# A change to a kernel

A Trainium2 kernel in raw Bass for eight cores. Each change is traced through the code before it is run; then its result is given, and at the end why.

## The inputs

The reference program's inputs, by name, type and shape, before any split over the cores:

~~~text
L0_attn_hidden_states: float32 [1, 1024, 256]
L0_attn_W_qkvz: float32 [256, 12288]
L0_attn_W_ba: float32 [256, 64]
L0_attn_conv_w: float32 [8192, 4]
L0_attn_dt_bias: float32 [32]
L0_attn_A_log: float32 [32]
L0_attn_norm_weight: float32 [128]
L0_attn_W_out: float32 [4096, 256]
L0_ffn_w_router: float32 [256, 16]
L0_ffn_we1: float32 [16, 256, 128]
L0_ffn_we3: float32 [16, 256, 128]
L0_ffn_we2: float32 [16, 128, 256]
L0_ffn_ws1: float32 [256, 512]
L0_ffn_ws3: float32 [256, 512]
L0_ffn_ws2: float32 [512, 256]
L0_c: float32 [1, 256]
L0_wmod: float32 [256, 1536]
~~~

## The kernel

This version passes the check below. Parts that the changes do not touch are left out, as marked.

~~~python
import numpy as np
import concourse.bass as bass
from concourse import mybir
from contextlib import ExitStack
F32 = mybir.dt.float32
F32R = mybir.dt.float32r
ALU = mybir.AluOpType
ACT = mybir.ActivationFunctionType
AX = mybir.AxisListType
CORES = 8
T, D = 1024, 256
C = 128
NC = T // C
OWN = NC - 1
KT = D // 128
NP = 16
NH = 2 * NP
PW = 768
QCOL, KCOL, VCOL, ZCOL = 0, 128, 256, 512
TAPS = 4
QT = C + TAPS - 1
NE, NS, TOPK = 16, 4, 4
NT = NE + NS
HB = 64
BB = 16
QB = 2 * BB
NB = C // BB
UG = 8
NU = 2 * NC
SLOTS = 100
PE_SLOTS = {
# ... lines 32 to 48 left out
ACT_SLOTS = {
# ... lines 50 to 65 left out
DVE_SLOTS = {
# ... lines 67 to 82 left out
POOL_SLOTS = {
# ... lines 84 to 87 left out
SP_SLOTS = {
# ... lines 89 to 94 left out
FIRST = ("gate_rows", "decays_turned", "products_turned", "exps", "decay", "gates", "residual_gates", "softplus", "beta",
         "products", "tables")
def order(slots):
    parts = [(n * SLOTS + at, n, i, name, j) for n in range(NP) for i, (name, ats) in enumerate(slots.items())
             if "@" not in name and (n == 0 or name not in FIRST)
             for j, at in enumerate(slots.get(f"{name}@{n}", ats))]
    return [(n, name, j) for _, n, _, name, j in sorted(parts)]
def history(j):
    return [u for u in range(4 * j, 4 * j + 4) if u % NC != OWN]
A_PARTS, I_PARTS = ("k", "v0", "nk", "kk", "v1", "qz", "kq", "vt"), ("y0", "kt", "u0", "y1", "u1", "z0", "zt", "t1", "g", "xo")
A_BANKS, I_BANKS = 2, 3
NORM = 54
C_ID = 0
C_MASK = C_ID + 4 * 128
C_ONE = C_MASK + QB
C_N = C_ONE + 1
class Count:
    def __init__(self, sem, per):
        self.sem, self.per, self.passed = sem, per, {}
    def need(self, eng, n, k):
        value = n * self.per + k
        if value > self.passed.get(eng, 0):
            eng.wait_ge(self.sem, value)
            self.passed[eng] = value
def adaln_block(nc, x, valid, w_qkvz, w_ba, conv_w, dt_bias, a_log, norm_w, w_out, w_router, we1, we3, we2,
                ws1, ws3, ws2, c_in, wmod, consts, d_alpha, d_last, d_blocks, d_inverses, out):
    ctx = ExitStack()
    with ctx:
        def sb(name, shape, dtype=F32):
            return ctx.enter_context(nc.sbuf_tensor(name, shape, dtype))
        def sem(name):
            return ctx.enter_context(nc.semaphore(name))
        def counted(name, per):
            return Count(sem(name), per)
        cst = sb("cst", [128, C_N])
        h_hi, h_lo = sb("h_hi", [128, KT, T], F32R), sb("h_lo", [128, KT, T], F32R)
        h_own = sb("h_own", [128, KT, QT])
        w_hi, w_lo = sb("w_hi", [128, KT, 3 * 128], F32R), sb("w_lo", [128, KT, 3 * 128], F32R)
# ... lines 133 to 144 left out
        sq_k = sb("sq_k", [128, NC, C])
        lt = sb("lt", [128, NU, C])
        am = [sb(f"am{i}", [128, NU, C]) for i in range(2)]
        amq = [sb(f"amq{i}", [128, 2, C]) for i in range(3)]
        km = sb("km", [128, NU, C])
        vp = [sb(f"vp{i}", [128, NC, 2, C]) for i in range(2)]
        nt = [sb(f"nt{i}", [128, BB, BB]) for i in range(2)]
        xg = [sb(f"xg{i}", [128, BB, BB]) for i in range(2)]
        pg = sb("pg", [128, BB, BB])
        xd = sb("xd", [128, NU, QB])
        xt = sb("xt", [128, NU, HB])
        xc = sb("xc", [128, NU, QB])
        yc = sb("yc", [128, NU, HB])
        xf = sb("xf", [128, NU, C])
        xo = sb("xo", [128, 2, C])
        gk = [sb(f"gk{i}", [128, NU, C]) for i in range(2)]
        st = sb("st", [128, 2, C])
        rr = sb("rr", [128, 2, C])
        uu = sb("uu", [128, 2, C])
        o1 = sb("o1", [128, 2, C])
        o2 = sb("o2", [128, 2, C])
        ogt = sb("ogt", [128, 2, C])
        tab = sb("tab", [128, NP, 3, 2, NC])
        nk = [sb(f"nk{i}", [128, 5, NC]) for i in range(3)]
        sj = sb("sj", [128, 2, NC])
        wl = [sb(f"wl{i}", [128, 2, NC]) for i in range(2)]
        half = sb("half", [128, 2, NC])
        ss = sb("ss", [128, 4, 2])
        nw = sb("nw", [128, 1])
        sm = sb("sm", [128, 128])
        modc = sb("modc", [128, 8])
        shift = sb("shift", [128, KT, NC])
        vld = sb("vld", [128, NC])
        gate = sb("gate", [128, 2, D])
        acc = sb("acc", [128, D])
        acc2 = kT[2][:, 0:2, :].rearrange("p a b -> p (a b)")
        x_own = kT[2][:, 2:4, :].rearrange("p a b -> p (a b)")
        bank = [ctx.enter_context(nc.psum_tensor(f"bank{i}", [128, 512], F32)) for i in range(8)]
        A_RING, I_RING, STEP, OB = bank[0:2], bank[2:5], bank[5:7], bank[7]
        ident = cst[:, C_ID:C_ID + 128]
        ones = cst[:, C_ONE:C_ONE + 1]
        def bc(ap, shape):
            return ap.broadcast_to(shape)
        flags = {}
        def flag(name):
            if name not in flags:
                flags[name] = sem(name)
            return flags[name]
        steps = {}
        def link(eng, name, ins):
            steps[name] = steps.get(name, 0) + 1
            ins.then_inc(flag(name), 1)
            eng.wait_ge(flag(name), steps[name])
        w_in = [counted(f"w_loaded{i}", 16) for i in range(2)]
        cw_in = [counted(f"taps_loaded{i}", 48) for i in range(2)]
        wo_in = [counted(f"wout_loaded{i}", 16) for i in range(3)]
        al_in = counted("decays_loaded", 16)
        split = counted("weights_split", 1)
        hi_ready = counted("weights_rounded", 1)
        full = {part: counted(f"{part}_filled", len(PE_SLOTS[part])) for part in A_PARTS + I_PARTS}
        k_copied, v0_copied, v1_copied = (counted(f"{w}_copied", 2) for w in ("keys", "first_values", "second_values"))
        qz_done = counted("query_and_gate_copied", 1)
        k_tap = counted("key_tap_added", 2)
        v_tap = [counted(f"value_tap_added{h}", 2) for h in range(2)]
        q_tap = counted("query_tap_added", 2)
        k_conv, q_conv, v_conv = (counted("key_conv", 1), counted("query_conv", 1),
                                  [counted(f"value_conv{h}", 1) for h in range(2)])
        k_silu, q_silu = counted("key_silu", 1), counted("query_silu", 1)
        v_silu = [counted(f"value_silu{h}", 1) for h in range(2)]
        sqk_ready, sqq_ready = counted("key_squares", 1), counted("query_squares", 1)
        nk_ready, nq_ready = counted("key_norms", 1), counted("query_norm", 1)
        inv_norm = counted("inverse_norms_ready", 1)
        sj_ready = counted("key_factors_ready", 1)
        wl_ready = counted("key_scales_ready", 1)
        rs_ready = counted("roots_ready", 2)
        lt_ready = counted("decay_products_ready", 4)
        kk_copied = counted("key_products_scaled", 4)
        am_ready = counted("triangles_ready", 2)
        amq_ready = counted("query_products_ready", 1)
        km_done = counted("keys_scaled", 4)
        vp_done = counted("values_scaled", 4)
        blocks_stored, blocks_in = counted("blocks_in_dram", 16 * NB), counted("blocks_loaded", 16)
        base = counted("substitution_steps", 2 * (BB - 1))
        inverses_stored, xd_in = counted("inverses_in_dram", 16), counted("inverses_placed", 16 * NB)
        turned = counted("blocks_turned", 2)
        yc_ready, xc_added, xt_turned, xf_copied = (counted(w, 2) for w in (
            "level0_product", "level0_added", "level0_turned", "level0_copied"))
        y1_done, p_done = counted("level1_product", 2), counted("level1_added", 2)
        z0_done, zt_done, t1_done = (counted(w, 1) for w in ("first_last_product", "both_last_products", "second_added"))
        g_done, xo_done = counted("g_copied", 4), counted("own_inverse_turned", 1)
        ks_full, r_ready = counted("key_state_full", 2 * OWN), counted("r_ready", 2 * OWN)
        gr_full, st_ready = counted("state_step_full", 2 * OWN), counted("state_ready", 2 * OWN)
        qs_full, pu_full, pu_copied = (counted(w, 1) for w in ("query_state_full", "query_u_full", "query_u_copied"))
        o1_ready, o2_ready, og_full, ogt_ready, wo_full, acc_done = (counted(w, 1) for w in (
            "o1_ready", "o2_ready", "o_turned", "o_turned_copied", "out_full", "out_added"))
        acc_half = counted("first_half_added", 1)
        ss_ready, f_step = counted("square_sums", 2), counted("scale_steps", 3)
        drained = {"k": k_copied, "v0": v0_copied, "nk": nk_ready, "kk": kk_copied, "v1": v1_copied, "qz": qz_done,
                   "kq": amq_ready, "vt": vp_done, "y0": yc_ready, "kt": km_done, "u0": xc_added, "y1": y1_done,
                   "u1": p_done, "z0": z0_done, "zt": zt_done, "t1": t1_done, "g": g_done, "xo": xo_done}
        banks, before = {}, {}
        for parts, ring in ((A_PARTS, A_RING), (I_PARTS, I_RING)):
            fills = [fill for fill in order(PE_SLOTS) if fill[1] in parts]
            for i, fill in enumerate(fills):
                banks[fill] = ring[i % len(ring)]
                before[fill] = fills[i - len(ring)] if i >= len(ring) else None
        def bank_of(n, part, j):
            return banks[n, part, j]
# ... lines 253 to 255 left out
        x_v = x.rearrange("(c p) d -> p c d", p=128)
        al_v = d_alpha.rearrange("(g h) c t -> g (h c) t", h=2)
        xs = vT[:, :, :].rearrange("p a (b d) -> p (a b) d", d=D)
        am_flat = [a[:, :, :].rearrange("p u c -> p (u c)") for a in am]
        wmod_sb = am_flat[0][:, 0:KT * 4 * D].rearrange("p (k m) -> p k m", k=KT)
        wgate_sb = am_flat[1][:, 0:KT * 2 * D].rearrange("p (k m) -> p k m", k=KT)
        pre = xt[:, :, :].rearrange("p a b -> p (a b)").rearrange("p (a b) -> p a b", b=128)
        hT = vp[1][:, :, :, :].rearrange("p c a b -> p (c a b)").rearrange("p (k t) -> p k t", k=KT)
        wba_sb = pre[:, 0, :].rearrange("p (k m) -> p k m", k=KT)
        dtb, alg = pre[:, 1, 0:NH], pre[:, 1, NH:2 * NH]
# ... lines 266 to 278 left out
        def flat(t):
            return t[:, :, :].rearrange("p a b -> p (a b)")
        BAB, MODB, GATEB = bank[4], bank[5], bank[6]
        e_w1 = [t.rearrange("p (e k h) -> p e k h", k=KT, h=128) for t in (
            xpad[0][:, 0:T], xpad[1][:, 0:T], flat(lt)[:, 0:T], flat(lt)[:, T:2 * T])]
        e_w3 = [t.rearrange("p (e k h) -> p e k h", k=KT, h=128) for t in (
            flat(km)[:, 0:T], flat(km)[:, T:2 * T], xpad[2][:, 0:T], cacc[1][:, 0:T])]
# ... lines 286 to 290 left out
        HE, QE = NE // 2, NE // 4
        def expert(t):
            if t < NE:
                return e_w1[t // QE][:, t % QE], e_w3[t // QE][:, t % QE], e_w2[t // HE][:, t % HE]
            return s_w1[:, t - NE], s_w3[:, t - NE], s_w2[:, t - NE]
        x2 = o1[:, :, :].rearrange("p a b -> p (a b)")
        h2 = rr
        gT = kT[0][:, 0:4, :]
        sg = kT[0][:, 4:8, :]
        lg = kT[1][:, 0, 0:NE]
        pv = kT[1][:, 1, 0:NE + TOPK]
        rep = kT[1][:, 2, 0:NE + TOPK]
        top = kT[1][:, 3, 0:8]
        cwt = kT[1][:, 4, 0:NT]
        row = kT[1][:, 5, 0:1]
        block = ctx.enter_context(nc.Block())
        @block.sync
        def _(sp):
            sp.dma_start(xs, x_v).then_inc(flag("x_loaded"), 16)
            sp.dma_start(cT, c_in.rearrange("a (k p) -> p (a k)", p=128), allow_slow_non_contiguous=True).then_inc(
                flag("c_loaded"), 16)
            wm_v = wmod.rearrange("(k p) (a m) -> p k a m", p=128, m=D)
            for i, slot in enumerate((0, 1, 3, 4)):
                sp.dma_start(wmod_sb[:, :, i * D:(i + 1) * D], wm_v[:, :, slot, :]).then_inc(flag("wmod_loaded"), 16)
            sp.dma_start(cst[:, :], consts).then_inc(flag("consts_loaded"), 16)
            sp.dma_start(vld[:, :], valid).then_inc(flag("valid_loaded"), 16)
            sp.dma_start(wba_sb, w_ba.rearrange("(k p) m -> p k m", p=128)).then_inc(flag("wba_loaded"), 16)
            sp.dma_start(dtb, bc(dt_bias.unsqueeze(0), [128, NH])).then_inc(flag("gates_loaded"), 16)
            sp.dma_start(alg, bc(a_log.unsqueeze(0), [128, NH])).then_inc(flag("gates_loaded"), 16)
            for i, slot in enumerate((2, 5)):
                sp.dma_start(wgate_sb[:, :, i * D:(i + 1) * D], wm_v[:, :, slot, :]).then_inc(flag("wgate_loaded"), 16)
            sp.dma_start(nw[:, :], norm_w.unsqueeze(1)).then_inc(flag("nw_loaded"), 16)
            def weights(n):
                par = n % 2
                split.need(sp, n - 2, 1)
                full["qz"].need(sp, n - 2, 1)
                sp.dma_start(wq[par][:, :, :], w_v[:, :, n * PW:(n + 1) * PW]).then_inc(w_in[par].sem, 16)
                k_conv.need(sp, n - 2, 1)
                q_conv.need(sp, n - 2, 1)
                v_conv[0].need(sp, n - 2, 1)
                v_conv[1].need(sp, n - 2, 1)
                sp.dma_start(cw[par][:, 0:1, :], cw_v[:, NP + n:NP + n + 1, :]).then_inc(cw_in[par].sem, 16)
                sp.dma_start(cw[par][:, 1:2, :], cw_v[:, n:n + 1, :]).then_inc(cw_in[par].sem, 16)
                sp.dma_start(cw[par][:, 2:4, :], cw_v[:, 2 * (NP + n):2 * (NP + n) + 2, :]).then_inc(cw_in[par].sem, 16)
            def decays(n):
                am_ready.need(sp, n - 1, 2)
                wl_ready.need(sp, n - 1, 1)
                amq_ready.need(sp, n - 1, 1)
                sp.dma_start(lt[:, :, :], bc(al_v[n:n + 1], [128, NU, C])).then_inc(al_in.sem, 16)
            def out_weights(n):
                wo_full.need(sp, n - 3, 1)
                sp.dma_start(wo[n % 3][:, :, :], wo_v[:, 2 * n:2 * n + 2, :]).then_inc(wo_in[n % 3].sem, 16)
            def gather(n):
                am_ready.need(sp, n, 2)
                blocks_in.need(sp, n - 2, 16)
                for b in range(NB):
                    sp.dma_start(d_blocks[n % 2, :, b].rearrange("u i t -> i u t"),
                                 am[n % 2][BB * b:BB * (b + 1), :, BB * b:BB * (b + 1)]).then_inc(blocks_stored.sem, 16)
            def load_blocks(n):
                blocks_stored.need(sp, n, blocks_stored.per)
                base.need(sp, n - 2, base.per)
                sp.dma_start(nt[n % 2][:, :, :].rearrange("p i t -> p (i t)"),
                             d_blocks[n % 2].rearrange("u b i t -> (u b) (i t)")).then_inc(blocks_in.sem, 16)
            def store_inverses(n):
                base.need(sp, n, base.per)
                xd_in.need(sp, n - 2, xd_in.per)
                sp.dma_start(d_inverses[n % 2].rearrange("u b i t -> (u b) (i t)"),
                             xg[n % 2][:, :, :].rearrange("p i t -> p (i t)")).then_inc(inverses_stored.sem, 16)
            def scatter(n):
                inverses_stored.need(sp, n, 16)
                full["u0"].need(sp, n - 1, 2)
                turned.need(sp, n - 1, 2)
                if n == 0:
                    sp.wait_ge(flag("pads_cleared"), 1)
                for b in range(NB):
                    at = BB * (b % 2)
                    sp.dma_start(xd[BB * b:BB * (b + 1), :, at:at + BB],
                                 d_inverses[n % 2, :, b].rearrange("u i t -> i u t")).then_inc(xd_in.sem, 16)
            weights(0)
            weights(1)
            sp.wait_ge(flag("last_ready"), 1)
            sp.dma_start(d_last, last32).then_inc(flag("last_in_dram"), 16)
            sp.wait_ge(flag("decays_ready"), 1)
            sp.dma_start(d_alpha.rearrange("h c t -> h (c t)"),
                         alT.rearrange("h c t -> h (c t)")).then_inc(flag("decays_in_dram"), 16)
            sp.wait_ge(flag("last_in_dram"), 16)
            sp.dma_start(lastb, bc(d_last.rearrange("h c -> (h c)").unsqueeze(0), [128, NH * NC])).then_inc(
                flag("last_spread"), 16)
            sp.wait_ge(flag("decays_in_dram"), 16)
            steps_of = {"weights": weights, "decays": decays, "gather": gather, "blocks_in": load_blocks,
                        "out_weights": out_weights, "blocks_out": store_inverses, "scatter": scatter}
# ... lines 382 to 419 left out
        PE = nc.tensor
        @block.tensor
        def _(pe):
# ... lines 423 to 441 left out
            for c in range(NC):
                for k in range(KT):
                    pe.wait_ge(flag(f"hT_ready{k}"), c + 1)
                for k in range(KT):
                    last = PE.matmul(BAB[:, 64 * c:64 * (c + 1)], hT[:, k, C * c:C * (c + 1)], wba_sb[:, k, :],
                                     start=(k == 0), stop=(k == KT - 1))
            last.then_inc(flag("gates_projected"), 1)
            def fill(n, part, j=0):
                held = before[n, part, j]
                if held is not None:
                    read = drained[held[1]]
                    read.need(pe, held[0], (held[2] + 1) * read.per // full[held[1]].per)
                return bank_of(n, part, j)
            def project(b, col, q):
                parts = [(w, h, k) for w, h in ((w_hi, h_hi), (w_hi, h_lo), (w_lo, h_hi)) for k in range(KT)]
                for i, (w, h, k) in enumerate(parts):
                    last = PE.matmul(b[:, :], w[:, k, col - KCOL:col - KCOL + 128], h[:, k, 512 * q:512 * (q + 1)],
                                     start=(i == 0), stop=(i == len(parts) - 1))
                return last
            def blocks(b, at, g, lhs, rhs, rows=(0, QB, HB, HB + QB), shift=0):
                for i in range(UG):
                    u = UG * g + i
                    for p in rows:
                        last = PE.matmul(b[p + shift:p + shift + QB, at + QB * i:at + QB * (i + 1)], lhs(u, p), rhs(u, p),
                                         start=True, stop=True)
                return last
            def block(t):
                return lambda u, p: t[p:p + QB, u, 0:QB]
            def turned_block(u, p):
                at = QB if p == HB + QB else 0
                return xt[p:p + QB, u, at:at + QB]
            def part(n, name, j):
                keys, a = kT[n % 3], am[n % 2]
                if name == "gate_rows":
                    pe.wait_ge(flag("silu_c_spread"), 1)
                    pe.wait_ge(flag("wgate_loaded"), 32)
                    for j in range(2):
                        for k in range(KT):
                            last = PE.matmul(GATEB[:, D * j:D * (j + 1)], scb[:, k, :],
                                             wgate_sb[:, k, j * D:(j + 1) * D], start=(k == 0), stop=(k == KT - 1))
                    last.then_inc(flag("gate_rows"), 1)
                elif name == "decays_turned":
                    pe.wait_ge(flag("alpha_ready"), 1)
                    pe.wait_ge(flag("b_copied"), 1)
                    pe.wait_ge(flag("mods_stored"), 1)
                    for c in range(NC):
                        last = PE.transpose(bank[4 + c // 4][0:NH, 128 * (c % 4):128 * (c % 4 + 1)],
                                            tmp[3][:, NH * c:NH * (c + 1)], ident)
                    last.then_inc(flag("alpha_turned"), 1)
                elif name == "products_turned":
                    pe.wait_ge(flag("products_ready"), 1)
                    pe.wait_ge(flag("gates_stored"), 1)
                    for c in range(NC):
                        last = PE.transpose(bank[6][:, NH * c:NH * (c + 1)], eT[:, c, :], ident[0:NH, 0:NH])
                    last.then_inc(flag("products_turned"), 1)
                elif name in ("k", "v0", "v1"):
                    b = fill(n, name, j)
                    split.need(pe, n, 1)
                    if n == 0:
                        pe.wait_ge(flag("h_split"), 2)
                    project(b, {"k": KCOL, "v0": VCOL, "v1": VCOL + 128}[name], j).then_inc(full[name].sem, 1)
                elif name == "nk":
                    b = fill(n, name)
                    sqk_ready.need(pe, n, 1)
                    for c in range(NC):
                        last = PE.matmul(b[:, NORM * c:NORM * c + C], sq_k[:, c, :], bc(ones, [128, C]), start=True, stop=True)
                    last.then_inc(full["nk"].sem, 1)
                elif name == "kk":
                    b = fill(n, name, j)
                    k_silu.need(pe, n, 1)
                    for i in range(4):
                        c = 4 * j + i
                        last = PE.matmul(b[:, C * i:C * (i + 1)], keys[:, c, :], keys[:, c, :], start=True, stop=True)
                    last.then_inc(full["kk"].sem, 1)
                elif name == "qz":
                    b = fill(n, name)
                    w_in[n % 2].need(pe, n // 2, 16)
                    for k in range(KT):
                        PE.matmul(b[:, 0:QT], wq[n % 2][:, k, QCOL:QCOL + 128], h_own[:, k, :],
                                  start=(k == 0), stop=(k == KT - 1))
                    for k in range(KT):
                        last = PE.matmul(b[:, 256:512], h_own[:, k, TAPS - 1:QT], wq[n % 2][:, k, ZCOL:ZCOL + D],
                                         start=(k == 0), stop=(k == KT - 1))
                    last.then_inc(full["qz"].sem, 1)
                elif name == "kq":
                    b = fill(n, name)
                    q_silu.need(pe, n, 1)
                    PE.matmul(b[:, 0:C], keys[:, OWN, :], qT[n % 3][:, :], start=True, stop=True)
                    sqq_ready.need(pe, n, 1)
                    PE.matmul(b[:, C:C + 1], sq_q[:, :], ones, start=True, stop=True).then_inc(full["kq"].sem, 1)
                elif name == "vt":
                    b = fill(n, name, j)
                    for h in range(2):
                        v_silu[h].need(pe, n, 1)
                    for i in range(4):
                        c, h = 2 * j + i // 2, i % 2
                        last = PE.transpose(b[:, C * i:C * (i + 1)], vT[:, h, C * c:C * (c + 1)], ident)
                    last.then_inc(full["vt"].sem, 1)
                elif name == "y0":
                    if n == 0:
                        pe.wait_ge(flag("tables_ready"), 1)
                    b = fill(n, name, j)
# ... lines 544 to 547 left out
                elif name == "kt":
                    b = fill(n, name, j)
                    for c in range(4 * j, min(4 * j + 4, OWN)):
                        last = PE.transpose(b[:, C * (c % 4):C * (c % 4 + 1)], keys[:, c, :], ident)
                    last.then_inc(full["kt"].sem, 1)
# ... lines 553 to 664 left out
            def hidden(t):
# ... lines 666 to 670 left out
                if t >= 4:
                    pe.wait_ge(flag("hidden_ready"), t - 3)
                for i, w in enumerate((w1, w3)):
                    for k in range(KT):
                        last = PE.matmul(bank[2 + t % 4][:, 128 * i:128 * (i + 1)], w[:, k, :], h2[:, k, :],
                                         start=(k == 0), stop=(k == KT - 1))
                last.then_inc(flag("hidden_full"), 1)
            def down(t):
                pe.wait_ge(flag("hidden_ready"), t + 1)
                if t >= 2:
                    pe.wait_ge(flag("down_added"), t - 1)
                PE.matmul(bank[6 + t % 2][:, 0:D], gT[:, t % 4, :], expert(t)[2], start=True, stop=True).then_inc(
                    flag("down_full"), 1)
# ... lines 684 to 689 left out
        def _(act):
            A = nc.scalar.activation
# ... lines 692 to 694 left out
            for c in range(NC):
                act.wait_ge(flag("rows_turned0"), KT * (c // 4) + 1)
                A(hT[:, 0, C * c:C * (c + 1)], bank[c // 4][:, C * (c % 4):C * (c % 4 + 1)], ACT.Identity,
                  bias=shift[:, 0, c:c + 1], scale=modc[:, 2:3]).then_inc(flag("hT_ready0"), 1)
            act.wait_ge(flag("hT_ready0"), NC)
            A(h_hi[:, 0, :], hT[:, 0, :], ACT.Copy).then_inc(flag("h_rounded"), 1)
            act.wait_ge(flag("hT_ready1"), NC)
            A(h_own[:, :, :], hT[:, :, T - QT:T], ACT.Copy).then_inc(flag("h_split"), 1)
            def group(g):
                return slice(UG * g, UG * (g + 1))
            def units(b, at, p, size, w):
                return b[p:p + size, at:at + UG * w].rearrange("p (u c) -> p u c", u=UG)
            def filled(n, name, j=0):
                full[name].need(act, n, j + 1)
                return bank_of(n, name, j)
            def part(n, name, j):
# ... lines 711 to 790 left out
                elif name == "kt":
# ... lines 792 to 796 left out
                    b = filled(n, name, q)
                    for c in range(4 * q, min(4 * q + 4, OWN)):
                        last = A(km[:, NC * h + c, :], b[:, C * (c % 4):C * (c % 4 + 1)], ACT.Copy, scale=wl[n % 2][:, h, c:c + 1])
                    last.then_inc(km_done.sem, 1)
# ... lines 801 to 867 left out
        V = nc.vector
        @block.vector
        def _(dve):
            def then(ins):
                link(dve, "dve_step", ins)
            V.memset(half[:, 0, :], 0.5)
            V.memset(half[:, 1, :], -0.5)
            V.memset(nhalf, -0.5)
            for t in xpad:
                V.memset(t[:, 0:3], 0.0)
            V.memset(xf[0:HB, :, HB:C], 0.0)
            for lo in (0, HB):
                V.memset(xf[lo:lo + QB, :, lo + QB:lo + HB], 0.0)
            V.memset(acc[:, :], 0.0)
            V.memset(xd[:, :, :], 0.0)
            then(V.memset(zero32, 0.0))
            V.tensor_copy(half[:, 0, 0:1], half[:, 0, 1:2]).then_inc(flag("pads_cleared"), 1)
            dve.wait_ge(flag("silu_c"), 1)
            V.tensor_copy(scb, bc(scT.unsqueeze(2), [128, KT, 128])).then_inc(flag("silu_c_spread"), 1)
            dve.wait_ge(flag("x_loaded"), 16)
            for c in range(NC):
                last = V.bn_stats(stat[:, c, :], xs[:, c, :])
            then(last)
            for c in range(NC):
                last = V.bn_aggr(mv[:, c, :], stat[:, c, :])
            last.then_inc(flag("variances0"), 1)
            dve.wait_ge(flag("rstd0"), 1)
            dve.wait_ge(flag("variances0"), 1)
            for c in range(NC):
                V.tensor_scalar(xs[:, c, :], xs[:, c, :], mv[:, c, 0:1], rstd[:, c:c + 1], ALU.subtract,
                                ALU.mult).then_inc(flag("rows_normed0"), 1)
            dve.wait_ge(flag("mod_columns"), 1)
            mb = MODB[:, 0:8].rearrange("p (a b) -> p a b", a=4)
            mc = modc[:, :].rearrange("p (a b) -> p a b", a=4)
            V.tensor_copy(mc[:, 0:4:2, :], mb[:, 0:4:2, :])
            then(V.tensor_scalar(mc[:, 1:4:2, :], mb[:, 1:4:2, :], 1.0, None, ALU.add))
            dve.wait_ge(flag("valid_loaded"), 16)
            V.tensor_tensor(shift[:, :, :], bc(modc[:, 0:2].unsqueeze(2), [128, KT, NC]),
                            bc(vld[:, :].unsqueeze(1), [128, KT, NC]), ALU.mult).then_inc(flag("mods_stored"), 1)
            dve.wait_ge(flag("mods_stored"), 1)
            for c in range(NC):
                dve.wait_ge(flag("rows_turned0"), KT * (c // 4) + 2)
                V.tensor_scalar(hT[:, 1, C * c:C * (c + 1)], bank[2 + c // 4][:, C * (c % 4):C * (c % 4 + 1)], modc[:, 3:4],
                                shift[:, 1, c:c + 1], ALU.mult, ALU.add).then_inc(flag("hT_ready1"), 1)
            dve.wait_ge(flag("hT_ready1"), NC)
            dve.wait_ge(flag("nw_loaded"), 16)
            V.tensor_scalar(nw[:, :], nw[:, :], -1.0, None, ALU.mult).then_inc(flag("nw_ready"), 1)
            V.tensor_copy(h_hi[:, 1, :], hT[:, 1, :]).then_inc(flag("own_h_rounded"), 1)
            dve.wait_ge(flag("own_h_rounded"), 1)
            V.tensor_tensor(h_lo[:, 1, :], hT[:, 1, :], h_hi[:, 1, :], ALU.subtract)
            dve.wait_ge(flag("h_rounded"), 1)
            V.tensor_tensor(h_lo[:, 0, :], hT[:, 0, :], h_hi[:, 0, :], ALU.subtract).then_inc(flag("h_split"), 1)
            ba = BAB[:, :].rearrange("p (c g k r) -> p c g k r", c=NC, g=NP, k=2)
            aa, neg, y, gg, bb = tmp[0], tmp[1], tmp[2], tmp[4], tmp[5]
            den, s2 = tmp[1], tmp[4]
            def by_head(t):
                return t.rearrange("p (c g r) -> p c g r", c=NC, g=NP)
            def table(kind):
                return tab[:, :, kind, :, :]
            def heads_first(t):
                return t.rearrange("p (c g r) -> p g r c", c=NC, g=NP)
            def decay_products(n, q):
                al_in.need(dve, n, 16)
                d = lt[:, 4 * q:4 * q + 4, :].rearrange("p a b -> p (a b)")
                V.tensor_tensor_scan(d, d, cst[:, C_ID:C_ID + 512], 0.0, ALU.mult, ALU.add).then_inc(lt_ready.sem, 1)
            def group(g):
                return slice(UG * g, UG * (g + 1))
            def filled(n, name, j=0):
                full[name].need(dve, n, j + 1)
                return bank_of(n, name, j)
            def part(n, name, j):
                norms, taps = nk[n % 3], cw[n % 2]
                if name == "gates":
                    dve.wait_ge(flag("gates_projected"), 1)
                    dve.wait_ge(flag("gates_loaded"), 32)
                    then(V.tensor_copy(by_head(aa), ba[:, :, :, 1, :]))
                    then(V.tensor_tensor(aa.rearrange("p (c h) -> p c h", c=NC), aa.rearrange("p (c h) -> p c h", c=NC),
                                         bc(dtb.unsqueeze(1), [128, NC, NH]), ALU.add))
                    then(V.tensor_scalar(neg, aa, -1.0, None, ALU.mult))
                    V.tensor_tensor(neg, aa, neg, ALU.min).then_inc(flag("neg_abs_ready"), 1)
                    V.tensor_copy(by_head(bb), ba[:, :, :, 0, :]).then_inc(flag("b_copied"), 1)
                elif name == "residual_gates":
                    dve.wait_ge(flag("gate_rows"), 1)
                    g_all = gate[:, :, :].rearrange("p a b -> p (a b)")
                    V.tensor_scalar(sign, GATEB[:, :], 0.0, 2.0, ALU.is_ge, ALU.mult)
                    then(V.tensor_scalar(mag, GATEB[:, :], -1.0, None, ALU.mult))
                    then(V.tensor_tensor(mag, GATEB[:, :], mag, ALU.max))
                    then(V.tensor_scalar(mag, mag, 0.25, None, ALU.max))
                    V.scalar_tensor_tensor(out=g_all, in0=sign, scalar=-1.0, in1=mag, op0=ALU.add,
                                           op1=ALU.mult).then_inc(flag("gates_stored"), 1)
                elif name == "softplus":
                    if j == 0:
                        dve.wait_ge(flag("exp_ready"), 3)
                        then(V.tensor_scalar(den, y, 2.0, None, ALU.add))
                        then(V.reciprocal(den, den))
                        then(V.tensor_tensor(y, y, den, ALU.mult))
                        then(V.tensor_tensor(s2, y, y, ALU.mult))
                    elif j == 1:
                        then(V.tensor_scalar(den, s2, 1.0 / 19, None, ALU.mult))
                        for k in range(8, 0, -1):
                            then(V.scalar_tensor_tensor(out=den, in0=den, scalar=1.0 / (2 * k + 1), in1=s2, op0=ALU.add,
                                                        op1=ALU.mult))
                    else:
                        then(V.scalar_tensor_tensor(out=den, in0=den, scalar=1.0, in1=y, op0=ALU.add, op1=ALU.mult))
                        then(V.tensor_scalar(aa, aa, 0.0, None, ALU.max))
                        then(V.scalar_tensor_tensor(out=aa, in0=den, scalar=2.0, in1=aa, op0=ALU.mult, op1=ALU.add))
                        V.tensor_tensor(gg.rearrange("p (c h) -> p c h", c=NC), aa.rearrange("p (c h) -> p c h", c=NC),
                                        bc(tmp[6][:, 0:NH].unsqueeze(1), [128, NC, NH]), ALU.mult).then_inc(flag("g_ready"), 1)
                elif name == "beta":
                    dve.wait_ge(flag("exp_ready"), 3)
# ... lines 978 to 1011 left out
                elif name == "nk":
# ... lines 1013 to 1020 left out
                    else:
# ... lines 1022 to 1025 left out
                        if n == 0:
                            dve.wait_ge(flag("beta_stored"), 1)
                        V.tensor_tensor(sj[:, :, :], tab[:, n, 2, :, :], bc(norms[:, 2:3, :], [128, 2, NC]),
                                        ALU.mult).then_inc(sj_ready.sem, 1)
                elif name == "decays":
                    decay_products(n, j)
                elif name == "wl":
                    sj_ready.need(dve, n, 1)
                    lt_ready.need(dve, n, 4)
                    km_done.need(dve, n - 2, 4)
                    V.tensor_tensor(wl[n % 2][:, :, :], sj[:, :, :], lt[:, :, C - 1].rearrange("p (h c) -> p h c", h=2),
                                    ALU.mult).then_inc(wl_ready.sem, 1)
                elif name in ("v0_conv", "v1_conv"):
# ... lines 1039 to 1053 left out
                elif name == "kq":
# ... lines 1055 to 1058 left out
                    for h in range(2):
                        last = V.scalar_tensor_tensor(out=amq[n % 3][:, h, :], in0=b[:, 0:C], scalar=sj[:, h, OWN:OWN + 1],
                                                      in1=lt[:, NC * h + OWN, :], op0=ALU.mult, op1=ALU.mult)
                    last.then_inc(amq_ready.sem, 1)
                elif name == "substitute":
# ... lines 1064 to 1071 left out
                    for i in ((1, 2, 3, 4), (5, 6, 7, 8), (9, 10, 11, 12, 13, 14))[j]:
                        rest = [128, i, BB - 1 - i]
                        base.need(dve, n, 2 * i)
                        V.tensor_tensor(pg[:, 0:i, i + 1:BB], bc(inverse[:, 0:i, i:i + 1], rest),
                                        bc(block[:, i:i + 1, i + 1:BB], rest), ALU.mult).then_inc(base.sem, 1)
                        base.need(dve, n, 2 * i + 1)
                        V.tensor_tensor(inverse[:, 0:i, i + 1:BB], inverse[:, 0:i, i + 1:BB], pg[:, 0:i, i + 1:BB],
                                        ALU.subtract).then_inc(base.sem, 1)
                elif name == "turn":
                    xd_in.need(dve, n, xd_in.per)
# ... lines 1082 to 1084 left out
                elif name == "y0":
# ... lines 1086 to 1089 left out
                    V.tensor_tensor(yc[:, group(j), 0:QB], b[:, 0:UG * QB].rearrange("p (u c) -> p u c", u=UG),
                                    bc(cst[:, C_MASK:C_MASK + QB].unsqueeze(1), [128, UG, QB]),
                                    ALU.mult).then_inc(yc_ready.sem, 1)
                elif name == "u0":
# ... lines 1094 to 1126 left out
                elif name == "o1":
                    pu_copied.need(dve, n, 1)
                    qs_full.need(dve, n, 1)
                    for h in range(2):
                        last = V.scalar_tensor_tensor(out=o1[:, h, :], in0=OB[:, 256 + C * h:256 + C * (h + 1)],
                                                      scalar=tab[:, n, 0, h, OWN:OWN + 1], in1=o1[:, h, :],
                                                      op0=ALU.mult, op1=ALU.subtract)
                    last.then_inc(o1_ready.sem, 1)
                elif name == "o2":
# ... lines 1136 to 1160 left out
            dve.wait_ge(flag("rstd1"), 1)
            V.tensor_scalar(x2, acc[:, :], mv[:, 0, 0:1], rstd[:, 0:1], ALU.subtract, ALU.mult).then_inc(
                flag("rows_normed1"), 1)
            dve.wait_ge(flag("logits_full"), 1)
            then(V.tensor_reduce(row, bank[1][:, 0:NE], AX.X, ALU.max))
            V.tensor_tensor(lg, bank[1][:, 0:NE], bc(row, [128, NE]), ALU.subtract).then_inc(flag("logits_shifted"), 1)
            dve.wait_ge(flag("exp_logits"), 1)
            then(V.tensor_reduce(row, pv[:, 0:NE], AX.X, ALU.add))
            then(V.reciprocal(row, row))
            then(V.tensor_tensor(pv[:, 0:NE], pv[:, 0:NE], bc(row, [128, NE]), ALU.mult))
            then(V.max(top, pv[:, 0:NE]))
            V.memset(pv[:, NE:NE + TOPK], -1.0)
            then(V.memset(top[:, TOPK:8], -1.0))
            then(V.match_replace(rep, top, pv, -2.0))
            then(V.scalar_tensor_tensor(out=lg, in0=rep[:, 0:NE], scalar=-1.5, in1=pv[:, 0:NE], op0=ALU.is_lt,
                                        op1=ALU.mult))
            then(V.tensor_reduce(row, lg, AX.X, ALU.add))
            then(V.reciprocal(row, row))
            then(V.tensor_scalar(row, row, TOPK / (TOPK + 1.0), None, ALU.mult))
            V.memset(acc2[:, :], 0.0)
            V.tensor_tensor(cwt[:, 0:NE], lg, bc(row, [128, NE]), ALU.mult)
            then(V.memset(cwt[:, NE:NT], 1.0 / (TOPK + 1.0)))
            for t in range(NT + 2):
                if t < NT:
                    dve.wait_ge(flag("hidden_full"), t + 1)
                    dve.wait_ge(flag("silu_ready"), t + 1)
                    if t >= 4:
                        dve.wait_ge(flag("down_full"), t - 3)
                    V.tensor_tensor(gT[:, t % 4, :], bank[2 + t % 4][:, 128:256], sg[:, t % 4, :], ALU.mult).then_inc(
                        flag("hidden_ready"), 1)
                if t >= 2:
                    dve.wait_ge(flag("down_full"), t - 1)
                    if t >= 3:
                        dve.wait_ge(flag("down_added"), t - 2)
                    V.scalar_tensor_tensor(out=acc2[:, :], in0=bank[6 + t % 2][:, 0:D], scalar=cwt[:, t - 2:t - 1],
                                           in1=acc2[:, :], op0=ALU.mult, op1=ALU.add).then_inc(flag("down_added"), 1)
            dve.wait_ge(flag("down_added"), NT)
            then(V.tensor_tensor(acc2[:, :], acc2[:, :], gate[:, 1, :], ALU.mult))
            V.tensor_tensor(acc2[:, :], acc2[:, :], acc[:, :], ALU.add).then_inc(flag("out_ready"), 1)
        @block.gpsimd
        def _(pool):
            P = nc.gpsimd
            pool.wait_ge(flag("pads_cleared"), 1)
            def rstds(part, count):
                pool.wait_ge(flag(f"variances{part}"), 1)
                link(pool, "pool_step", P.tensor_scalar(rstd[:, 0:count], mv[:, 0:count, 1], 1e-5, None, ALU.add))
                P.tensor_tensor(rstd[:, 0:count], rstd[:, 0:count], nhalf[:, 0:count], ALU.pow).then_inc(
                    flag(f"rstd{part}"), 1)
            rstds(0, NC)
            def part(n, name, j):
                norms = nk[n % 3]
                if name == "split":
                    hi_ready.need(pool, n, 1)
                    P.tensor_tensor(w_lo[:, :, :], wq[n % 2][:, :, KCOL:ZCOL], w_hi[:, :, :], ALU.subtract).then_inc(
                        split.sem, 1)
                elif name == "triangle":
                    lt_ready.need(pool, n, 4)
                    kk_copied.need(pool, n, 2 * j + 2)
                    own = am[n % 2][:, :, :].rearrange("p (h c) i -> p h c i", h=2)[:, :, 4 * j:4 * j + 4, :]
                    decay = lt[:, :, :].rearrange("p (h c) i -> p h c i", h=2)[:, :, 4 * j:4 * j + 4, :]
                    P.tensor_tensor(own, own, decay, ALU.mult).then_inc(am_ready.sem, 1)
                elif name == "roots":
                    nk_ready.need(pool, n, 1)
                    nq_ready.need(pool, n, 1)
                    P.tensor_tensor(norms[:, 3, :], norms[:, 0, :], half[:, 0, :], ALU.pow).then_inc(rs_ready.sem, 1)
                    P.tensor_tensor(norms[:, 4, 0:1], norms[:, 1, 0:1], half[:, 1, 0:1], ALU.pow).then_inc(rs_ready.sem, 1)
                elif name == "scale":
                    total, t1, t2, t3 = (ss[:, k, :] for k in range(4))
                    ss_ready.need(pool, n, 2)
                    rs_ready.need(pool, n, 2)
                    acc_done.need(pool, n - 1, 1)
                    P.tensor_scalar(t1, total, 1.0 / C, 1e-6, ALU.mult, ALU.add).then_inc(f_step.sem, 1)
                    f_step.need(pool, n, 1)
                    P.tensor_tensor(t2, t1, half[:, 1, 0:2], ALU.pow).then_inc(f_step.sem, 1)
                    f_step.need(pool, n, 2)
                    P.tensor_scalar(t3, t2, nk[n % 3][:, 4, 0:1], None, ALU.mult).then_inc(f_step.sem, 1)
            for n, name, j in order(POOL_SLOTS):
                part(n, name, j)
            rstds(1, 1)
_INS = ["L0_attn_W_qkvz", "L0_attn_W_ba", "L0_attn_conv_w", "L0_attn_dt_bias", "L0_attn_A_log",
        "L0_attn_norm_weight", "L0_attn_W_out", "L0_ffn_w_router", "L0_ffn_we1", "L0_ffn_we3", "L0_ffn_we2",
        "L0_ffn_ws1", "L0_ffn_ws3", "L0_ffn_ws2", "L0_c", "L0_wmod"]
def constants():
    c = np.zeros((128, C_N), np.float32)
    c[:, C_ID:C_ID + 512] = np.tile(np.eye(128), (1, 4))
    r, q = np.arange(128)[:, None] % QB, np.arange(QB)[None, :]
    c[:, C_MASK:C_MASK + QB] = -1.0 * (r // BB > q // BB)
    c[:, C_ONE] = 1.0
    return c
def kernel(**inputs):
    import concourse.bacc as _bacc
    from concourse.bass_utils import run_bass_kernel_spmd as _run
    nc = _bacc.Bacc("TRN2", target_bir_lowering=False, num_devices=CORES)
    shared, args = {}, []
    args.append(nc.dram_tensor("in_x", (T, D), F32, kind="ExternalInput").ap())
    args.append(nc.dram_tensor("in_valid", (128, NC), F32, kind="ExternalInput").ap())
    for name in _INS:
        a = np.ascontiguousarray(inputs[name])
        shared[f"in_{name}"] = a
        args.append(nc.dram_tensor(f"in_{name}", a.shape, F32, kind="ExternalInput").ap())
    shared["in_constants"] = constants()
    args.append(nc.dram_tensor("in_constants", (128, C_N), F32, kind="ExternalInput").ap())
    args.append(nc.dram_tensor("decays", (NH, NC, C), F32, kind="Internal").ap())
    args.append(nc.dram_tensor("last_decays", (NH, NC), F32, kind="Internal").ap())
    args.append(nc.dram_tensor("diagonal_blocks", (2, NU, NB, BB, BB), F32, kind="Internal").ap())
    args.append(nc.dram_tensor("block_inverses", (2, NU, NB, BB, BB), F32, kind="Internal").ap())
    args.append(nc.dram_tensor("out_0", (C, D), F32, kind="ExternalOutput").ap())
# ... lines 1268 to 1277 left out
~~~

## The check

Each version is built for the chip and then run in the instruction-level simulator with its race detector on. The run must end, and the outputs must be finite and agree with the reference within bounds. A version can fail by a data race, a semaphore race, a deadlock, NaN or inf, wrong values, a read of memory that it has not written, or a refusal by the build. The simulator fills memory that was never written with NaN and refuses most reads of bytes that still belong to an earlier tile.

## Change 1, to the kernel above

~~~diff
--- before.py
+++ after.py
@@ -198,7 +198,7 @@
         w_in = [counted(f"w_loaded{i}", 16) for i in range(2)]
         cw_in = [counted(f"taps_loaded{i}", 48) for i in range(2)]
         wo_in = [counted(f"wout_loaded{i}", 16) for i in range(3)]
-        al_in = counted("decays_loaded", 16)
+        al_in = [counted(f"decays_loaded{q}", 16) for q in range(2)]
         split = counted("weights_split", 1)
         hi_ready = counted("weights_rounded", 1)
         full = {part: counted(f"{part}_filled", len(PE_SLOTS[part])) for part in A_PARTS + I_PARTS}
@@ -336,7 +336,8 @@
                 am_ready.need(sp, n - 1, 2)
                 wl_ready.need(sp, n - 1, 1)
                 amq_ready.need(sp, n - 1, 1)
-                sp.dma_start(lt[:, :, :], bc(al_v[n:n + 1], [128, NU, C])).then_inc(al_in.sem, 16)
+                for q, (lo, hi) in enumerate(((0, 4), (4, NU))):
+                    sp.dma_start(lt[:, lo:hi, :], bc(al_v[n:n + 1, lo:hi], [128, hi - lo, C])).then_inc(al_in[q].sem, 16)
             def out_weights(n):
                 wo_full.need(sp, n - 3, 1)
                 sp.dma_start(wo[n % 3][:, :, :], wo_v[:, 2 * n:2 * n + 2, :]).then_inc(wo_in[n % 3].sem, 16)
@@ -498,7 +499,7 @@
                     b = fill(n, name, j)
                     split.need(pe, n, 1)
                     if n == 0:
-                        pe.wait_ge(flag("h_split"), 2)
+                        pe.wait_ge(flag("h_split"), 3)
                     project(b, {"k": KCOL, "v0": VCOL, "v1": VCOL + 128}[name], j).then_inc(full[name].sem, 1)
                 elif name == "nk":
                     b = fill(n, name)
@@ -914,9 +915,7 @@
             V.tensor_scalar(nw[:, :], nw[:, :], -1.0, None, ALU.mult).then_inc(flag("nw_ready"), 1)
             V.tensor_copy(h_hi[:, 1, :], hT[:, 1, :]).then_inc(flag("own_h_rounded"), 1)
             dve.wait_ge(flag("own_h_rounded"), 1)
-            V.tensor_tensor(h_lo[:, 1, :], hT[:, 1, :], h_hi[:, 1, :], ALU.subtract)
-            dve.wait_ge(flag("h_rounded"), 1)
-            V.tensor_tensor(h_lo[:, 0, :], hT[:, 0, :], h_hi[:, 0, :], ALU.subtract).then_inc(flag("h_split"), 1)
+            V.tensor_tensor(h_lo[:, 1, :], hT[:, 1, :], h_hi[:, 1, :], ALU.subtract).then_inc(flag("h_split"), 1)
             ba = BAB[:, :].rearrange("p (c g k r) -> p c g k r", c=NC, g=NP, k=2)
             aa, neg, y, gg, bb = tmp[0], tmp[1], tmp[2], tmp[4], tmp[5]
             den, s2 = tmp[1], tmp[4]
@@ -927,7 +926,7 @@
             def heads_first(t):
                 return t.rearrange("p (c g r) -> p g r c", c=NC, g=NP)
             def decay_products(n, q):
-                al_in.need(dve, n, 16)
+                al_in[min(q, 1)].need(dve, n, 16)
                 d = lt[:, 4 * q:4 * q + 4, :].rearrange("p a b -> p (a b)")
                 V.tensor_tensor_scan(d, d, cst[:, C_ID:C_ID + 512], 0.0, ALU.mult, ALU.add).then_inc(lt_ready.sem, 1)
             def group(g):
@@ -1207,6 +1206,9 @@
                 P.tensor_tensor(rstd[:, 0:count], rstd[:, 0:count], nhalf[:, 0:count], ALU.pow).then_inc(
                     flag(f"rstd{part}"), 1)
             rstds(0, NC)
+            pool.wait_ge(flag("hT_ready0"), NC)
+            pool.wait_ge(flag("h_rounded"), 1)
+            P.tensor_tensor(h_lo[:, 0, :], hT[:, 0, :], h_hi[:, 0, :], ALU.subtract).then_inc(flag("h_split"), 1)
             def part(n, name, j):
                 norms = nk[n % 3]
                 if name == "split":
~~~

### Trace

1. Hunks in order.
   - `al_in` becomes a list of two counters, `decays_loaded0` and `decays_loaded1`, 16 per trip each.
   - `decays(n)`: one DMA into `lt[:, :, :]` becomes two, into `lt[:, 0:4, :]` and `lt[:, 4:16, :]`.
   - PE's first projection: the wait on `h_split` goes from 2 to 3.
   - DVE prologue: `h_lo[:, 0, :]` and the wait on `h_rounded` leave; `h_lo[:, 1, :]` now increments `h_split`.
   - `decay_products`: the wait is on `al_in[min(q, 1)]`.
   - Pool prologue: waits on `hT_ready0` (8) and `h_rounded` (1), then writes `h_lo[:, 0, :]` and increments `h_split`.

2. Shapes of the split DMA. `al_v = d_alpha.rearrange("(g h) c t -> g (h c) t", h=2)` has shape (16, 16, 128). The dims h (step 8*128 = 1024) and c (step 128) merge into one dim of 16 with step 128, so slicing it at 4 is regular. For q=0 the source `al_v[n:n+1, 0:4]` is [1, 4, 128], broadcast to [128, 4, 128], the shape of `lt[:, 0:4, :]`. For q=1 it is [1, 12, 128] into `lt[:, 4:16, :]`. Together they cover units 0 to 15 once, without overlap.

3. Does each scan wait for its own bytes? `d = lt[:, 4 * q:4 * q + 4, :]` takes units 0-3 for q=0, 4-7 for q=1, 8-11 for q=2 and 12-15 for q=3. `min(q, 1)` gives counters 0, 1, 1, 1. Counter 0 covers 0-3 and counter 1 covers 4-15, so every scan waits for the DMA that fills it. `lt_ready` stays at 4 per trip.

4. Values. At n=0, `need(dve, 0, 16)` is 16 on each semaphore. At n=7 it is 7*16 + 16 = 128, and at n=15 it is 256. Each semaphore receives 16 per trip, so these match. `passed` lives in each Count object, so passing on counter 0 does not suppress the first wait on counter 1; q=2 and q=3 skip a repeated wait that q=1 already made on the same engine.

5. Can two DMAs in flight share a semaphore? The DMA page of the Trainium skill warns that early engine completions of a later transfer can fill the count of an earlier one. Here `decays(n)` first does `am_ready.need(sp, n - 1, 2)`. Pool's `triangle` raises `am_ready` only after `lt_ready.need(pool, n, 4)`, and all four scans of a trip come after both of that trip's waits. So at n=1 both semaphores stand at 16 with their waits already passed before either receives another increment. The two transfers of one trip use different semaphores and have no need of a mutual order.

6. Is `lt` overwritten while still read? Both DMAs are issued after the three waits on `am_ready`, `wl_ready` and `amq_ready` for n-1, which stand before the loop over q. Behind the scans, a trip's printed readers are `triangle`, `wl` and the `kq` product, and each has its wait. At n=0 the needed values are not positive, so no wait is emitted; the source write was awaited with `decays_in_dram`, 16.

7. `h_split` total. The increments are: ACT's copy into `h_own`, DVE's `h_lo[:, 1, :]`, and Pool's `h_lo[:, 0, :]`. That is 3, and PE waits for 3. A wait for the full total cannot be met by a subset, whichever order the three arrive in. Whether an omitted line waits on `h_split` or uses `al_in` as a single counter cannot be seen.

8. What PE needs: `h_hi` and `h_lo`, both halves. `h_hi[:, 0, :]` is ACT's, under `h_rounded`; Pool waits for that before its own increment, so PE is covered through Pool. `h_hi[:, 1, :]` is DVE's; DVE waits on `own_h_rounded` before the subtract that increments `h_split`. The lost route through DVE's `h_rounded` wait is thus replaced.

9. Operands of the new Pool instruction. `hT` is a view of `vp[1]` in SBUF, and `h_hi`, `h_lo` are SBUF tensors, so the PSUM ban for this engine is not touched. The dtypes are F32 and F32R in, F32R out. The kernel's `split` has the same form: `P.tensor_tensor(w_lo, wq, w_hi, ALU.subtract)`, with w_lo and w_hi F32R and wq F32. Shapes are [128, 1024] for all three.

10. Are Pool's inputs complete? `hT_ready0` reaches 8 from ACT's eight chunk writes of `hT[:, 0, :]`, each attached to its engine instruction. `h_rounded` is raised by ACT's copy into `h_hi[:, 0, :]`. Its neighbours on Pool are `rstds(0, NC)`, which writes `rstd`, and the slot parts. The GPSIMD page warns that consecutive Pool instructions are no barrier between cores, but this one reads nothing that Pool wrote, and no printed Pool part reads `h_lo`.

11. Could Pool's waits close a cycle? `hT_ready0` needs ACT, which needs PE's row transposes and DVE's normed rows; the latter need `rstd0`, which Pool raises in `rstds(0, NC)` before the new waits. ACT reaches `h_rounded` after only `hT_ready0`, ahead of its `hT_ready1` wait. The omitted start of ACT (692 to 694) is not judged. Nothing printed before `h_rounded` waits for a later Pool step, so the chain ends.

12. Who may overwrite `hT` while Pool still reads it? Formerly DVE read it in its own queue. `vp[1]` next receives values on odd trips, from the drain of `vt`. That drain follows PE's `vt` fill at n=1, which PE issues after its n=0 projections, hence after `h_split` reached 3 and Pool's read had completed. DVE's next steps write `tmp`, `sign` and `mag`, whose definitions are omitted, so an alias there cannot be excluded. One fact bears on it: `gates` does not wait for ACT's `h_own` copy from the last 131 columns of `hT`, so at least that tail would already conflict if `aa` lay in it.

13. Other protection from DVE's dropped wait. It told DVE that ACT had finished the copy into `h_hi[:, 0, :]`. No printed DVE step afterwards writes `h_hi`. DVE reads `BAB` only after `gates_projected`, which PE raises after all `hT_ready0` and `hT_ready1` increments. ACT's reads of banks 0 and 1 come before PE's ring fills through the same waits, so no bank conflict opens.

14. Space: no tensor is added, and one semaphore more is allocated. The printed counters come to about 90 and the flags to some dozens.

15. Forecast: no fault appears in the printed lines. The riskiest new access is Pool's read of `hT[:, 0, :]` against later reuse of `vp[1]`; `pe.wait_ge(flag("h_split"), 3)` closes it for the value drain. What remains is the omitted aliases and waits. The version is expected to pass.

Verdict before the run: it passes the check (chance of passing: 87 in 100).

### Result

The version passed the check.

## Why change 1 passed

A near version failed with a semaphore race:

~~~text
SemaphoreRace: DVE (I-10930) waits for semaphore $107 decays_loaded >= 16, which can be met by SP (I-81) (incremented it to 16) and also by SP (I-84) (incremented it to 64): on hardware the wait may pass after either.
~~~

From that version to this one:

~~~diff
--- before.py
+++ after.py
@@ -199,5 +199,5 @@
         cw_in = [counted(f"taps_loaded{i}", 48) for i in range(2)]
         wo_in = [counted(f"wout_loaded{i}", 16) for i in range(3)]
-        al_in = counted("decays_loaded", 64)
+        al_in = [counted(f"decays_loaded{q}", 16) for q in range(2)]
         split = counted("weights_split", 1)
         hi_ready = counted("weights_rounded", 1)
@@ -337,7 +337,6 @@
                 wl_ready.need(sp, n - 1, 1)
                 amq_ready.need(sp, n - 1, 1)
-                for q in range(4):
-                    sp.dma_start(lt[:, 4 * q:4 * q + 4, :], bc(al_v[n:n + 1, 4 * q:4 * q + 4], [128, 4, C])).then_inc(
-                        al_in.sem, 16)
+                for q, (lo, hi) in enumerate(((0, 4), (4, NU))):
+                    sp.dma_start(lt[:, lo:hi, :], bc(al_v[n:n + 1, lo:hi], [128, hi - lo, C])).then_inc(al_in[q].sem, 16)
             def out_weights(n):
                 wo_full.need(sp, n - 3, 1)
@@ -928,5 +927,5 @@
                 return t.rearrange("p (c g r) -> p g r c", c=NC, g=NP)
             def decay_products(n, q):
-                al_in.need(dve, n, 16 * (q + 1))
+                al_in[min(q, 1)].need(dve, n, 16)
                 d = lt[:, 4 * q:4 * q + 4, :].rearrange("p a b -> p (a b)")
                 V.tensor_tensor_scan(d, d, cst[:, C_ID:C_ID + 512], 0.0, ALU.mult, ALU.add).then_inc(lt_ready.sem, 1)
~~~

The change could most easily break where a trip's decays arrive in more than one transfer while scans start on parts of them. In the near version four DMAs of one trip all increment the single `decays_loaded`, and `al_in.need(dve, n, 16 * (q + 1))` lets the first scan go at 16. The message shows the fault: the wait for 16 can be met by SP (I-81) and also by SP (I-84), so 16 does not say that units 0 to 3 have landed. The rule is in the DMA page of the Trainium skill too: transfers need not complete in the order of issue, a later one's engine increments can fill an earlier one's count, and each in-flight slot wants its own semaphore. So the hazard is real on the chip.

This version sends two DMAs, each with `.then_inc(al_in[q].sem, 16)`, and scans wait with `al_in[min(q, 1)].need(dve, n, 16)`. Scan 0 reads units 0 to 3, filled under counter 0; scans 1 to 3 read units 4 to 15, filled under counter 1. Within a trip each wait has one possible source.

Across trips, `am_ready.need(sp, n - 1, 2)` holds the next pair back: Pool raises `am_ready` only after `lt_ready.need(pool, n, 4)`, hence after all four scans.

The trace in hindsight. The forecast was right. Steps 3 and 5 decided it: each scan's wait counts one transfer per trip, and the next trip's pair waits behind `am_ready`. The sums recount: 128 at n=7, 256 at n=15, and three `h_split` increments against a wait of 3. A clause of step 5 is false: it says that all four scans of a trip come after both of that trip's waits, but scan 0 waits on counter 0 alone. Its conclusion stands, because `lt_ready` reaches 4 per trip only with scans 1 to 3, which do follow the wait on counter 1. Step 9 gives `wq` as F32, which no printed line shows. Steps 7 and 11 set aside left-out lines, and step 12 left a possible alias of `tmp`, `sign` or `mag` with `hT` open. The pass settles these doubts for the check: no race or hang was reported. It settles nothing about a chip.

To carry over. When one DMA is split so that consumers can start on a part, check that each part waited for separately has its own semaphore or is issued only after the increments of the earlier parts on that semaphore have arrived, and that the next round's transfers on the same semaphore are issued only after the waits of this round have passed or the increments that they count have arrived.
